# A change to a kernel

A Trainium2 kernel in raw Bass for eight cores. Each change is traced through the code before it is run; then its result is given, and at the end why.

## The inputs

From the reference program:

~~~python
kernel_name = 'mk_seq_preln_d1_jaxref_1024_b41d9e'
def setup_inputs(seed: int = 0):
    np.random.seed(seed)
    _w = jnp.asarray
    def _L0_attn_setup():
        import jax, jax.numpy as jnp
        import numpy as np
        BLOCK = 1024
        def _block_cumsum_flat(x):
            shape = x.shape
            flat = x.reshape(-1, BLOCK)
            y = jnp.cumsum(flat, axis=-1)
            return y.reshape(shape)
        key = jax.random.key(seed)
        k1, k2, k3 = jax.random.split(key, 3)
        b, s, h = (8, 4096, 1024)
        x = jax.random.normal(k1, (b, s, h), dtype=jnp.float32)
        bound = 1.0 / np.sqrt(h)
        W = jax.random.uniform(k2, (h, h), dtype=jnp.float32, minval=-bound, maxval=bound)
        bias = jax.random.uniform(k3, (h,), dtype=jnp.float32, minval=-bound, maxval=bound)
        return {'x': x, 'W': W, 'bias': bias}
    _L0_attn_in = _L0_attn_setup()
    def _L0_ffn_setup():
        import jax, jax.numpy as jnp
        import numpy as np
        D_IN, D_HID = (1024, 4096)
        def _ternary(key, shape):
            return jax.random.randint(key, shape, -1, 2).astype(jnp.float32)
        def _tlin(x, w, s):
            return jnp.einsum('bsi,oi->bso', x, w) * s
        key = jax.random.key(seed)
        ks = jax.random.split(key, 12)
        inv = lambda fan: 1.0 / np.sqrt(fan).astype(np.float32)
        return {'x': jax.random.normal(ks[0], (4, 2048, D_IN), dtype=jnp.float32), 'w1_w': _ternary(ks[1], (D_HID, D_IN)), 'w1_s': jax.random.uniform(ks[2], (D_HID,), dtype=jnp.float32) * inv(D_IN), 'w2_w': _ternary(ks[3], (D_HID, D_IN)), 'w2_s': jax.random.uniform(ks[4], (D_HID,), dtype=jnp.float32) * inv(D_IN), 'h1_w': _ternary(ks[5], (D_HID, D_HID)), 'h1_s': jax.random.uniform(ks[6], (D_HID,), dtype=jnp.float32) * inv(D_HID), 'h2_w': _ternary(ks[7], (D_HID, D_HID)), 'h2_s': jax.random.uniform(ks[8], (D_HID,), dtype=jnp.float32) * inv(D_HID), 'w3_w': _ternary(ks[9], (D_IN, D_HID)), 'w3_s': jax.random.uniform(ks[10], (D_IN,), dtype=jnp.float32) * inv(D_HID)}
    _L0_ffn_in = _L0_ffn_setup()
    _d = {
        "L0_attn_x": _L0_attn_in["x"],
        "L0_attn_W": _L0_attn_in["W"],
        "L0_attn_bias": _L0_attn_in["bias"],
        "L0_ffn_w1_w": _L0_ffn_in["w1_w"],
        "L0_ffn_w1_s": _L0_ffn_in["w1_s"],
        "L0_ffn_w2_w": _L0_ffn_in["w2_w"],
        "L0_ffn_w2_s": _L0_ffn_in["w2_s"],
        "L0_ffn_h1_w": _L0_ffn_in["h1_w"],
        "L0_ffn_h1_s": _L0_ffn_in["h1_s"],
        "L0_ffn_h2_w": _L0_ffn_in["h2_w"],
        "L0_ffn_h2_s": _L0_ffn_in["h2_s"],
        "L0_ffn_w3_w": _L0_ffn_in["w3_w"],
        "L0_ffn_w3_s": _L0_ffn_in["w3_s"],
    }
    _x0 = _d["L0_attn_x"]
    _d["L0_attn_x"] = jax.random.normal(jax.random.fold_in(jax.random.key(seed), 1), (8, 2048, 1024), dtype=_x0.dtype)
    del _x0
    return _d
~~~

## The kernel

This version passes the check below. Parts that the changes do not touch are left out, as marked.

~~~python
import numpy as np
import ml_dtypes
import concourse.bass as bass
import concourse.mybir as mybir
from contextlib import ExitStack
from concourse.bass_utils import run_bass_kernel_spmd
BF16NP = ml_dtypes.bfloat16
F32 = mybir.dt.float32
BF16 = mybir.dt.bfloat16
AF = mybir.ActivationFunctionType
ALU = mybir.AluOpType
ADD, SUB, MUL = ALU.add, ALU.subtract, ALU.mult
P = 128
C = 1024
HT = 512
NCH = 2
TPC = NCH * C
# ... lines 18 to 24 left out
SECOND_BANK = (5, 4)
NU = 52
NQ = 44
def first(n):
    return n % NU in (16, 32, 48)
def order_of(n):
    return ORDER_FIRST if first(n) else ORDER
def opener(n, p):
    return (OPENS_FIRST if first(n) else OPENS)[p]
def layer_of(i):
    return "w12" if i < 16 else "h1" if i < 32 else "h2" if i < 48 else "w3"
def group_of(n):
    c, i = divmod(n, NU)
    return NQ * c + (i // 2 if i < 16 else i - 8)
def last_unit(q):
    c, g = divmod(q, NQ)
    return NU * c + (2 * g + 1 if g < 8 else g + 8)
def doubled(n):
    c, i = divmod(n, NU)
    return (NU + 16) * c + (2 * (i + 1) if i < 16 else 16 + i + 1)
def pairs_upto(n):
    c, i = divmod(n, NU)
    return 16 * c + min(i + 1, 16)
def hidden_upto(n):
    c, i = divmod(n, NU)
    return 32 * c + max(0, min(i + 1, 48) - 16)
def outs_upto(n):
    c, i = divmod(n, NU)
    return 4 * c + max(0, i + 1 - 48)
def plain_upto(n):
    return n + 1 - outs_upto(n)
PLACES = {}
for _c, _first in ((0, dict(B11=1, B21=8, B22=3, B12=2, T1=2, T3=0, T2=5, T4=6, X=4, XT=7)),
                   (1, dict(B11=1, B21=2, B22=3, B12=8, T1=8, T3=4, T2=7, T4=6, X=5, XT=0))):
    PLACES[_c, "h1"] = dict(_first, free=(_first["X"], _first["XT"]))
    for _l, _n in (("h1", "h2"), ("h2", "w3")):
        _o = PLACES[_c, _l]
        PLACES[_c, _n] = dict(B11=_o["free"][0], B21=_o["free"][1], B12=_o["B11"], T1=_o["B11"], B22=_o["T2"],
                              T3=_o["T1"], T2=_o["B21"], T4=_o["T3"], free=(_o["B22"], _o["T4"]))
# ... lines 64 to 76 left out
NEXT = {"w12": "h1", "h1": "h2", "h2": "w3"}
RHS = {1: "B11", 2: "B21", 3: "B22", 4: "T4", 5: "T1", 6: "T2", 7: "T3"}
def tensor_order():
# ... lines 80 to 84 left out
    for n in range(NCH * NU):
        out += [("P", n, p) for p in order_of(n)]
# ... lines 87 to 89 left out
PE_AT = {k: i + 1 for i, k in enumerate(tensor_order())}
CHAINS = [k for k in tensor_order() if k[0] not in ("P", "H") or (k[0] == "H" and k[1:] not in ((0, 0), (0, 1), (0, 2)))
          or (k[0] == "P" and opener(k[1], k[2]) == k[2])]
CHAIN_AT = {k: i for i, k in enumerate(CHAINS)}
for _o in range(3):
    CHAIN_AT["H", 0, _o] = CHAIN_AT["H0", _o]
def build_nc():
    nc = bass.Bass("TRN2", target_bir_lowering=False)
    def din(name, shape, dt=F32):
        return nc.dram_tensor(name, shape, dt, kind="ExternalInput").ap()
# ... lines 100 to 111 left out
    ones_d = din("ones", [P, P], BF16)
    outT = nc.dram_tensor("outT", [1024, TPC], F32, kind="ExternalOutput").ap()
    x1d = nc.dram_tensor("x1d", [1024, TPC], F32, kind="Internal").ap()
    xnd = nc.dram_tensor("xnd", [P, 8192], BF16, kind="Internal").ap()
    sp12 = nc.dram_tensor("sp12", [P, 8192], BF16, kind="Internal").ap()
    sp22 = nc.dram_tensor("sp22", [P, 8192], BF16, kind="Internal").ap()
    with ExitStack() as stack:
        ec = stack.enter_context
        def sb(name, n, dt):
            return ec(nc.sbuf_tensor(name, [P, n], dt))
        def sem(name):
            return ec(nc.semaphore(name))
        sl = [sb("sl%d" % i, 8192, BF16) for i in range(9)]
# ... lines 125 to 130 stand in the diff
        sh1_sb = sb("sh1_sb", 32, F32)
        sh2_sb = sb("sh2_sb", 32, F32)
        s3_sb = sb("s3_sb", 8, F32)
        bias_sb = sb("bias_sb", 8, F32)
        cst = sb("cst", 3, F32)
        ps = [ec(nc.psum_tensor("ps%d" % i, [P, C], F32)) for i in range(4)]
        s_const, s_brow = sem("s_const"), sem("s_brow")
        s_wl = [sem("s_wl%d" % i) for i in range(ND)]
        s_x0l = [[sem("s_x0l%d_%d" % (h, i)) for i in range(ND)] for h in range(2)]
        s_x1l = [sem("s_x1l%d" % i) for i in range(ND)]
        s_x1 = [sem("s_x1_%d" % c) for c in range(NCH)]
        s_xnst, s_xnld = sem("s_xnst"), sem("s_xnld")
        s_w = [[sem("s_w%d_%d" % (i, b)) for b in range(4)] for i in range(2)]
        s_st12 = [sem("s_st12_%d" % i) for i in range(2)]
        s_st22 = [sem("s_st22_%d" % i) for i in range(2)]
        s_b12 = [sem("s_b12_%d" % i) for i in range(2)]
        s_b22 = [sem("s_b22_%d" % i) for i in range(2)]
        s_rx = [sem("s_rx%d" % i) for i in range(4)]
        s_out = [sem("s_out%d" % i) for i in range(4)]
        s_pe = sem("s_pe")
        v_set, v_bsum, v_wcum, v_bias = sem("v_set"), sem("v_bsum"), sem("v_wcum"), sem("v_bias")
        v_xbf, v_var, v_xc, v_xn = sem("v_xbf"), sem("v_var"), sem("v_xc"), sem("v_xn")
        v_t, v_x1 = sem("v_t"), sem("v_x1")
        v_S = {k: sem("v_S%d" % k) for k in (1, 2, 3, 4)}
        v_T = {k: sem("v_T%d" % k) for k in (1, 2, 3, 4)}
        v_X = {k: sem("v_X%d" % k) for k in (1, 2, 3, 4)}
        v_uD = sem("v_uD")
        v_u2, v_q, v_c22, v_c12, v_c21 = sem("v_u2"), sem("v_q"), sem("v_c22"), sem("v_c12"), sem("v_c21")
        v_r12, v_r21, v_r22 = sem("v_r12"), sem("v_r21"), sem("v_r22")
        e_c11 = sem("e_c11")
        a_sq, a_cast, a_mbf, a_msq = sem("a_sq"), sem("a_cast"), sem("a_mbf"), sem("a_msq")
        a_ln, a_exp = sem("a_ln"), sem("a_exp")
        a_s1, a_s1s = sem("a_s1"), sem("a_s1s")
        a_c22, a_c12, a_c21 = sem("a_c22"), sem("a_c12"), sem("a_c21")
        g_u0, g_u1 = sem("g_u0"), sem("g_u1")
        block = ec(nc.Block())
        def f32(t, lo, n):
            return t[:, lo // 2: lo // 2 + 2 * n].bitcast(F32)
        def x_t(c, i):
            return f32(sl[2 * c + i // 4], 4096 * (i % 4), C)
        def w_raw(i):
            return f32(sl[4 + i // 4], 4096 * (i % 4), C)
        def w_cum(i):
            return sl[6][:, i * C:(i + 1) * C]
        def xbf(c, i):
            return sl[7 + c][:, i * C:(i + 1) * C]
        def xb2(c, i):
            return sl[4 + c][:, i * C:(i + 1) * C]
        def sq(k, c, i):
            t = {(1, 0): raw[1], (1, 1): raw[0], (2, 0): raw[1], (2, 1): sl[0]}[k, c]
            return t[:, i * C:(i + 1) * C]
        def half(ap, h):
            return ap[:, h * HT:(h + 1) * HT]
        def msq(k, c, h):
            return f32(sl[8], 8192 + 2048 * h, HT) if (k, c) == (2, 1) else tmp[:, 2048 + 512 * h: 2560 + 512 * h]
        def var(k, c, h):
            if (k, c) == (2, 1):
                return f32(sl[8], 12288 + 2048 * h, HT)
            lo = C * (k == 1 and c == 1) + HT * h
            return tmp[:, lo:lo + HT]
        def root1(c):
            return tmp[:, C * c: C * c + C]
        mbf = tmp[:, 3072:3584].bitcast(BF16)
        rbf = (tmp[:, 3584:4096].bitcast(BF16), sl[7][:, 7168:8192])
        ones_row = sums[:, 0:C]
# ... lines 196 to 201 left out
        def lhs(q, p):
            if p in (1, 2, 4, 7):
                return blk(q, {1: 0, 2: 1, 7: 2, 4: 3}[p])
            return ssum({5: 1, 6: 2, 3: 4}[p])
        def x_blk(c, i, h, k0=0, k1=4):
            t = sl[PLACES[c, "h1"]["X"]]
            return t[:, (4 * i + k0) * C: (4 * i + k1) * C].rearrange("p (k t) -> p k t", t=C)[:, :, h * HT:(h + 1) * HT]
        def x_sum(c, k):
            t = sl[PLACES[c, "h1"]["XT"]]
            j = {2: 0, 3: 1, 4: 2}[k]
            return t[:, j * 2048:(j + 1) * 2048]
        def x_sum3(c, k):
            return x_sum(c, k).rearrange("p (k t) -> p k t", t=HT)
        def rhs_first(c, p, k):
            if p in (1, 2, 3, 5):
                i, h = {1: (0, 0), 2: (1, 0), 3: (1, 1), 5: (0, 1)}[p]
                return sl[PLACES[c, "h1"]["X"]][:, (4 * i + k) * C + h * HT: (4 * i + k) * C + (h + 1) * HT]
            return x_sum(c, {6: 2, 7: 3, 4: 4}[p])[:, k * HT:(k + 1) * HT]
        def opnd(c, layer, name, k0, k1=None):
            t = sl[PLACES[c, layer][name]]
            return t[:, k0 * HT:(k0 + 1 if k1 is None else k1) * HT]
        def big(c, j):
            return f32(sl[PLACES[c, "h1"]["T4"]], 4096 * j, C)
        def s1_big(c):
            return big(c, 0)
        def s1s_big(c):
            return big(c, 1)
        def u2_big(c):
            return big(c, 2)
        def q_big(c):
            return big(c, 3)
        c21_big, c22_big = tmp[:, 0:1024], tmp[:, 1024:2048]
        gate0 = tmp[:, 2048:2560].bitcast(BF16)
        gate1 = tmp[:, 2560:3072].bitcast(BF16)
        def stage12(k):
            return tmp[:, 256 * (k % 2): 256 * (k % 2) + 256].bitcast(BF16)
# ... lines 238 to 245 stand in the diff
            return bank(("P", n, opener(n, p)))
        def one_bank(n, p):
            return half(bank_of(n, p), 1 if first(n) and p in SECOND_BANK else 0)
        def read_out(key):
            if key[0] == "BIAS":
                return v_bias, 1
            if key[0] == "LN":
                return v_var, ln_no(*key[1:])
            if key[0] == "H0":
                return v_x1, key[1] + 1
            if key[0] == "H":
                return v_x1, 8 * key[1] + key[2] + 1
            n, p = key[1], key[2]
# ... lines 259 to 262 left out
            if p == 3:
                return v_c22, doubled(n)
# ... lines 265 to 274 left out
        def _(e):
# ... lines 276 to 278 left out
            for h in range(2):
                for i in range(ND):
                    e.dma_start(out=half(x_t(0, i), h), in_=xT[i * P:(i + 1) * P, h * HT:(h + 1) * HT]
                                ).then_inc(s_x0l[h][i], 16)
            for i in range(ND):
                e.dma_start(out=x_t(1, i), in_=xT[i * P:(i + 1) * P, C:2 * C]).then_inc(s_x1l[i], 16)
            for c in range(NCH):
                for i in range(ND):
                    e.wait_ge(v_x1, ND * c + i + 1)
                    e.dma_start(out=x1d[i * P:(i + 1) * P, c * C:(c + 1) * C], in_=x_t(c, i)).then_inc(s_x1[c], 16)
            e.wait_ge(v_xn, 16)
            e.dma_start(out=xnd, in_=sl[5][:, :]).then_inc(s_xnst, 16)
            def spill(n, k):
                c, i = divmod(n, NU)
                j = (i - 16) % 16
                m = hidden_upto(n)
                if j < 15:
                    e.wait_ge(a_c22, m)
                    e.dma_start(out=sp22[:, j * HT:(j + 1) * HT], in_=stage22(k)).then_inc(s_st22[k % 2], 16)
                    e.wait_ge(a_c12, m + 2 * pairs_upto(n))
                    e.dma_start(out=sp12[:, j * HT:(j + 1) * HT], in_=stage12(k)).then_inc(s_st12[k % 2], 16)
                    return
                nxt = NEXT[layer_of(i)]
                done = 15 * (m // 16)
                for t in range(2):
                    e.wait_ge(s_st12[t], 16 * ((done + 1 - t) // 2))
                e.wait_ge(s_pe, PE_AT["P", n, 1])
                for t, (k0, k1) in enumerate(SPILL_PARTS):
                    e.dma_start(out=opnd(c, nxt, "B12", k0, k1), in_=sp12[:, k0 * HT:k1 * HT]).then_inc(s_b12[t], 16)
                for t in range(2):
                    e.wait_ge(s_st22[t], 16 * ((done + 1 - t) // 2))
                e.wait_ge(s_pe, PE_AT["P", n, 6])
                for t, (k0, k1) in enumerate(SPILL_PARTS):
                    e.dma_start(out=opnd(c, nxt, "B22", k0, k1), in_=sp22[:, k0 * HT:k1 * HT]).then_inc(s_b22[t], 16)
            k = 0
            for c in range(NCH):
                for i in range(16, 48):
                    n = NU * c + i
                    spill(n, k)
                    k += i % 16 < 15
                    if i == 31:
                        for t in range(2):
                            e.wait_ge(s_b12[t], 16 * (2 * c + 1))
                            e.wait_ge(s_b22[t], 16 * (2 * c + 1))
                    if i == 47 and c == 0:
# ... lines 324 to 349 stand in the diff
                        e.wait_ge(ready, cnt)
                        e.dma_start(out=outT[o * P:(o + 1) * P, c * C + h * HT: c * C + (h + 1) * HT], in_=t
                                    ).then_inc(s_out[b], 16)
            for b in range(4):
                e.wait_ge(s_out[b], 16 * 8)
        @block.gpsimd
        def _(e):
            def load(q, b):
                c, g = divmod(q, NQ)
                src, r = (w12, g) if g < 8 else (h1w, g - 8) if g < 24 else (h2w, g - 24) if g < 40 else (w3w, g - 40)
                r = 4 * r + b
                e.dma_start(out=blk(q, b), in_=src[r * P:(r + 1) * P, :]).then_inc(s_w[q % 2][b], 16)
# ... lines 362 to 378 left out
            for c in range(NCH):
                for p in range(16):
                    n = NU * c + p
                    if n == 0:
                        e.wait_ge(s_x1[0], 128)
                        e.wait_ge(s_x1[1], 128)
                    e.wait_ge(v_c22, doubled(n))
                    e.wait_ge(a_c12, hidden_upto(n) + 2 * pairs_upto(n))
                    for h, name in enumerate(("B12", "B22")):
                        e.tensor_tensor(opnd(c, "h1", name, p), half(gate1, h), half(c22_big, h), MUL).then_inc(g_u1, 1)
                    e.wait_ge(v_c21, doubled(n))
                    for h, name in enumerate(("B11", "B21")):
                        e.tensor_tensor(opnd(c, "h1", name, p), half(gate0, h), half(c21_big, h), MUL).then_inc(g_u0, 1)
                    if p % 2 == 1:
                        refill(NQ * c + p // 2)
                for i in range(16, NU):
                    refill(group_of(NU * c + i))
        @block.tensor
        def _(e):
# ... lines 398 to 437 left out
                m.then_inc(s_pe, 1)
            def weights_ready(n, p):
                q = group_of(n)
                if p in (1, 2, 4):
                    e.wait_ge(s_w[q % 2][{1: 0, 2: 1, 4: 3}[p]], 16 * (q // 2 + 1))
                else:
                    e.wait_ge(v_S[{5: 1, 6: 2, 7: 3, 3: 4}[p]], q + 1)
            def chain_ready(n, p):
                if p == opener(n, p):
                    wait_banks(("P", n, p))
                elif first(n) and p in SECOND_BANK:
                    pass
# ... lines 450 to 456 stand in the diff
                    e.wait_ge(v_q, doubled(n))
                else:
                    e.wait_ge(v_c22, doubled(n))
            def first_layer(c, pr):
                n = NU * c + pr
                q = group_of(n)
                for p in ORDER:
                    weights_ready(n, p)
                    chain_ready(n, p)
                    if pr == 0 and p in (1, 2, 3):
                        if c == 0:
                            e.wait_ge(v_xn, ND)
                        else:
                            e.wait_ge(s_xnld, 16)
                    elif pr == 0:
                        e.wait_ge(v_X[{5: 1, 6: 2, 7: 3, 4: 4}[p]], c + 1)
                    for h in range(2):
                        for k in range(4):
                            j = ((2 * (pr % 2) + h) * 4 + k) * P
                            m = e.matmul(half(bank_of(n, p), h), lhs(q, p)[:, j:j + P], rhs_first(c, p, k),
                                         start=(p == opener(n, p) and k == 0), stop=(k == 3), skip_group_check=True)
                    m.then_inc(s_pe, 1)
            def operand_ready(n, p, k):
                c, i = divmod(n, NU)
                l = (i - 16) // 16
                if p == 4:
                    if k in (0, 8):
                        e.wait_ge(v_T[4], T_NO[4, c, l, k + 8])
                elif l == 0:
                    if k in (0, 15):
                        if p in (1, 2, 3):
                            e.wait_ge(g_u1 if p == 3 else g_u0, 2 * (16 * c + max(k + 1, 15)))
                        else:
                            t = {5: 1, 6: 2, 7: 3}[p]
                            e.wait_ge(v_T[t], T_NO[t, c, 0, max(k + 1, 15)])
                elif p == 1:
                    if k == 0:
                        e.wait_ge(e_c11, doubled(n - 1))
                elif p == 2:
                    if k in (0, 15):
                        e.wait_ge(a_c21, 32 * c + 16 * l - (k == 0))
                elif p == 3:
                    if k in (0, 8):
                        e.wait_ge(s_b22[k // 8], 16 * (2 * c + l))
                    if k == 15:
                        e.wait_ge(a_c22, 32 * c + 16 * l)
                elif p == 6:
                    if k in (0, 8):
                        e.wait_ge(v_T[2], T_NO[2, c, l, k + 8])
# ... lines 506 to 525 stand in the diff
                if o == 2:
                    norm(1, 0, 1)
                wait_banks(("H0", o))
                attn_half(0, o, 0)
            for o in range(3):
                attn_half(0, o, 1)
            for o in range(3, 6):
                attn(0, o)
            norm(1, 1, 0)
            norm(1, 1, 1)
            attn(0, 6)
            attn(0, 7)
            attn(1, 0)
# ... lines 539 to 543 left out
            for c in range(NCH):
# ... lines 545 to 549 left out
                for i in range(16, NU):
                    unit(NU * c + i)
        @block.vector
        def _(e):
            def variance(k, c, h):
                e.wait_ge(a_msq, ln_no(k, c, h))
                e.scalar_tensor_tensor(var(k, c, h), half(bank(("LN", k, c, h)), 1), INV_D, msq(k, c, h), MUL, SUB
# ... lines 557 to 574 left out
            def residual(c, o):
# ... lines 576 to 581 left out
                e.tensor_tensor(h[:, :], h[:, :], root1(c), MUL).then_inc(v_t, 1)
                e.wait_ge(v_t, ND * c + o + 1)
                e.scalar_tensor_tensor(x_t(c, o), h[:, :], bias_sb[:, o:o + 1], x_t(c, o), ADD, ADD).then_inc(v_x1, 1)
            def weight_sum(q, k):
# ... lines 586 to 593 left out
                elif k == 2:
# ... lines 595 to 599 left out
                elif k == 3:
# ... lines 601 to 609 left out
            def x_sums(c):
                if c == 0:
                    e.wait_ge(v_xn, 8)
                else:
                    e.wait_ge(s_xnld, 16)
# ... lines 615 to 620 left out
            def t3(c, layer, k0, k1):
                e.tensor_tensor(opnd(c, layer, "T3", k0, k1), opnd(c, layer, "B22", k0, k1),
                                opnd(c, layer, "B12", k0, k1), SUB).then_inc(v_T[3], 1)
            def t2(c, layer, k0, k1, no):
                e.wait_ge(v_T[3], no)
                e.tensor_tensor(opnd(c, layer, "T2", k0, k1), opnd(c, layer, "T3", k0, k1),
                                opnd(c, layer, "B11", k0, k1), ADD).then_inc(v_T[2], 1)
            def t1(c, layer, k0, k1):
                e.tensor_tensor(opnd(c, layer, "T1", k0, k1), opnd(c, layer, "B12", k0, k1),
                                opnd(c, layer, "B11", k0, k1), SUB).then_inc(v_T[1], 1)
            def t4(c, l):
                layer = ("h1", "h2", "w3")[l]
                for k0, k1 in ((0, 8), (8, 16)):
                    e.tensor_tensor(opnd(c, layer, "T4", k0, k1), opnd(c, layer, "B21", k0, k1),
                                    opnd(c, layer, "T2", k0, k1), SUB).then_inc(v_T[4], 1)
            def scale2(pr, h):
                return s2_sb[:, 2 * pr + h: 2 * pr + h + 1]
            def first_layer(c, pr):
                n = NU * c + pr
                A, B, D = bank_of(n, 1), bank_of(n, 6), bank_of(n, 5)
                e.wait_ge(s_pe, PE_AT["P", n, 6])
                e.wait_ge(a_s1, plain_upto(n))
                if n:
                    e.wait_ge(a_c12, hidden_upto(n - 1) + 2 * pairs_upto(n - 1))
                e.tensor_tensor(u2_big(c), B[:, :], s1_big(c), ADD).then_inc(v_u2, 1)
# ... lines 646 to 652 stand in the diff
                if pr % 2 == 0:
                    weight_sum(group_of(n), 4)
                else:
                    weight_sum(group_of(n) + 1, 1)
                    weight_sum(group_of(n) + 1, 2)
                e.wait_ge(s_pe, PE_AT["P", n, 7])
                e.wait_ge(v_q, doubled(n))
                if n:
                    e.wait_ge(g_u1, 2 * pairs_upto(n - 1))
                if pr == 0 and c:
                    for b in range(4):
                        e.wait_ge(s_out[b], 64)
                for h in range(2):
                    e.scalar_tensor_tensor(half(c22_big, h), half(B, h), scale2(pr, h), half(q_big(c), h),
                                           MUL, ADD).then_inc(v_c22, 1)
                e.wait_ge(s_pe, PE_AT["P", n, 3])
                e.wait_ge(v_u2, n + 1)
                e.tensor_tensor(u2_big(c), D[:, :], u2_big(c), ADD).then_inc(v_c12, 1)
                e.wait_ge(s_pe, PE_AT["P", n, 4])
                if n:
                    e.wait_ge(g_u0, 2 * pairs_upto(n - 1))
                for h in range(2):
                    e.scalar_tensor_tensor(half(c21_big, h), half(B, h), scale2(pr, h), half(s1s_big(c), h),
                                           MUL, ADD).then_inc(v_c21, 1)
                if pr == 15:
                    weight_sum(group_of(n) + 1, 4)
                    weight_sum(group_of(n) + 1, 3)
# ... lines 680 to 683 left out
            def hidden_sums(c, k0, k1):
                e.wait_ge(g_u1, 2 * (16 * c + k1))
                e.wait_ge(g_u0, 2 * (16 * c + k1))
                if k0 == 0 and c == 0:
                    e.wait_ge(s_xnst, 16)
                    e.wait_ge(s_pe, PE_AT["LN", 2, 1, 1])
                t3(c, "h1", k0, k1)
                t2(c, "h1", k0, k1, T_NO[3, c, 0, k1])
                t1(c, "h1", k0, k1)
            def hidden(n):
                c, i = divmod(n, NU)
                B, D = one_bank(n, 6), one_bank(n, 5)
                q = group_of(n)
                nxt, l = NEXT[layer_of(i)], i // 16
                m = hidden_upto(n)
# ... lines 699 to 701 left out
                e.wait_ge(a_c12, m - 1 + 2 * pairs_upto(n))
                e.tensor_tensor(u2_h, B, s1_h, ADD).then_inc(v_u2, 1)
# ... lines 704 to 706 left out
                e.wait_ge(a_c22, m - 1)
                e.tensor_tensor(q_h, D, s1_h, ADD).then_inc(v_q, 1)
# ... lines 709 to 713 left out
                e.wait_ge(v_q, doubled(n))
                e.tensor_tensor(q_h, B, q_h, ADD).then_inc(v_c22, 1)
# ... lines 716 to 720 left out
                e.wait_ge(v_u2, n + 1)
                e.tensor_tensor(u2_h, D, u2_h, ADD).then_inc(v_c12, 1)
# ... lines 723 to 728 left out
                e.tensor_tensor(s1_h, B, s1_h, ADD).then_inc(v_c21, 1)
                if last:
                    e.wait_ge(a_c22, m)
                    e.wait_ge(a_c12, m + 2 * pairs_upto(n))
                    t3(c, nxt, 15, 16)
                    e.wait_ge(e_c11, doubled(n))
                    t2(c, nxt, 0, 8, T_NO[3, c, l, 8])
                    t2(c, nxt, 8, 16, T_NO[3, c, l, 16])
                    t1(c, nxt, 0, 16)
            def hidden_first(n):
                c, i = divmod(n, NU)
                B, B2, D, D2 = (one_bank(n, p) for p in (6, 4, 3, 5))
                q = group_of(n)
                l = (i - 16) // 16
                m = hidden_upto(n)
                e.wait_ge(s_pe, PE_AT["P", n, 6])
                e.wait_ge(a_s1, plain_upto(n))
                e.wait_ge(a_c12, m - 1 + 2 * pairs_upto(n))
                e.tensor_tensor(u2_h, B, s1_h, ADD).then_inc(v_u2, 1)
                e.wait_ge(v_u2, n + 1)
                e.tensor_tensor(u2_h, D, u2_h, ADD).then_inc(v_uD, 1)
# ... lines 750 to 759 left out
                e.tensor_tensor(s1_h, B, s1_h, ADD).then_inc(v_q, 1)
                e.wait_ge(v_q, doubled(n))
                if i == 16:
                    e.wait_ge(g_u1, 2 * pairs_upto(n))
                if m > 1:
                    e.wait_ge(a_c22, m - 1)
                e.tensor_tensor(q_h, D2, s1_h, ADD).then_inc(v_c22, 1)
                weight_sum(q + 1, 1)
                weight_sum(q + 1, 2)
                e.wait_ge(s_pe, PE_AT["P", n, 4])
                e.wait_ge(v_c22, doubled(n))
                e.tensor_tensor(s1_h, B2, s1_h, ADD).then_inc(v_c21, 1)
            def outputs(n):
# ... lines 773 to 790 stand in the diff
                e.wait_ge(s_pe, PE_AT["P", n, 2])
                e.wait_ge(s_rx[0], w)
# ... lines 793 to 804 stand in the diff
                e.wait_ge(s_pe, PE_AT["P", n, 3])
                e.wait_ge(v_r12, outs_upto(n))
                e.scalar_tensor_tensor(x12, D, sa, x12, MUL, ADD).then_inc(v_c12, 1)
                e.wait_ge(s_pe, PE_AT["P", n, 4])
                e.wait_ge(v_r21, outs_upto(n))
                e.scalar_tensor_tensor(x21, B, sb_, x21, MUL, ADD).then_inc(v_c21, 1)
                if c == 0 and j == 1:
                    x_sums(1)
# ... lines 813 to 825 stand in the diff
                e.wait_ge(v_T[2], T_NO[2, c, 2, 16])
                t4(c, 2)
                e.wait_ge(s_rx[0], w)
# ... lines 829 to 847 stand in the diff
                e.wait_ge(v_r21, outs_upto(n))
                e.scalar_tensor_tensor(x21, B2, sb_, x21, MUL, ADD).then_inc(v_c21, 1)
            e.memset(cst[:, 0:1], EPS)
            e.memset(cst[:, 1:2], -0.5)
            e.memset(cst[:, 2:3], 1.0)
            e.memset(ones_row, 1.0).then_inc(v_set, 1)
            e.wait_ge(v_set, 1)
            e.wait_ge(s_brow, 16)
            e.tensor_tensor_scan(bsum, ones_row[0:1, :], brow, 0.0, MUL, ADD).then_inc(v_bsum, 1)
            for i in range(ND):
                e.wait_ge(s_wl[i], 16)
                e.tensor_tensor_scan(w_cum(i), ones_row, w_raw(i), 0.0, MUL, ADD).then_inc(v_wcum, 1)
            for i in range(ND):
# ... lines 861 to 907 left out
            for c in range(NCH):
# ... lines 909 to 918 left out
                for i in range(16, NU):
                    n = NU * c + i
                    if i in (16, 32):
                        hidden_first(n)
                    elif i < 48:
                        hidden(n)
                    elif i == 48:
# ... lines 926 to 929 left out
        def _(e):
            for dst, src in ((ones_sb, ones_d), (s1_sb, s1c), (s2_sb, s2c), (sh1_sb, sh1c), (sh2_sb, sh2c), (s3_sb, s3c)):
# ... lines 932 to 938 left out
            def cast2(c, o):
                e.wait_ge(v_x1, ND * c + o + 1)
                e.activation(xb2(c, o), x_t(c, o), AF.Copy).then_inc(a_cast, 1)
                square(2, c, o)
            def mean_of(k, c, h):
# ... lines 944 to 947 left out
                e.activation(half(mbf, h), S, AF.Copy, scale=INV_D).then_inc(a_mbf, 1)
                e.activation(msq(k, c, h), S, AF.Square, scale=INV_D).then_inc(a_msq, 1)
            def root(k, c, h):
# ... lines 951 to 954 left out
                e.activation(v if k == 1 else half(rbf[c], h), v, AF.Exp, scale=cst[:, 1:2]).then_inc(a_exp, 1)
            def first_layer(c, pr):
                n = NU * c + pr
                A = bank_of(n, 1)
                e.wait_ge(s_pe, PE_AT["P", n, 1])
                if n:
                    e.wait_ge(v_u2, n)
                    e.wait_ge(v_c21, doubled(n - 1))
                e.activation(s1_big(c), A[:, :], AF.Copy).then_inc(a_s1, 1)
                for h in range(2):
                    e.activation(half(s1s_big(c), h), half(A, h), AF.Copy,
                                 scale=s2_sb[:, 2 * pr + h: 2 * pr + h + 1]).then_inc(a_s1s, 1)
                e.wait_ge(s_pe, PE_AT["P", n, 2])
                if n:
                    e.wait_ge(g_u0, 2 * pairs_upto(n - 1))
                for h in range(2):
                    e.activation(half(gate0, h), half(A, h), AF.Silu,
                                 scale=s1_sb[:, 2 * pr + h: 2 * pr + h + 1]).then_inc(e_c11, 1)
                e.wait_ge(v_c12, n + 1)
                if n:
                    e.wait_ge(g_u1, 2 * pairs_upto(n - 1))
                for h in range(2):
                    e.activation(half(gate1, h), half(u2_big(c), h), AF.Silu,
                                 scale=s1_sb[:, 2 * pr + h: 2 * pr + h + 1]).then_inc(a_c12, 1)
            def hidden(n, k):
                c, i = divmod(n, NU)
                j = i % 16
                nxt = NEXT[layer_of(i)]
                A = one_bank(n, 1)
# ... lines 984 to 986 left out
                if hidden_upto(n) > 1:
                    e.wait_ge(a_c21, hidden_upto(n) - 1)
                e.activation(s1_h, A, AF.Copy).then_inc(a_s1, 1)
                e.wait_ge(s_pe, PE_AT["P", n, 2])
                e.activation(opnd(c, nxt, "B11", j), A, AF.Gelu, scale=lo).then_inc(e_c11, 1)
                e.wait_ge(v_c22, doubled(n))
                if i == 16:
                    e.wait_ge(g_u0, 32 * (c + 1))
                if j < 15 and k >= 2:
                    e.wait_ge(s_st22[k % 2], 16 * (k // 2))
                e.activation(stage22(k) if j < 15 else opnd(c, nxt, "B22", 15), q_h, AF.Gelu, scale=hi).then_inc(a_c22, 1)
                e.wait_ge(v_c12, n + 1)
                if j < 15 and k >= 2:
                    e.wait_ge(s_st12[k % 2], 16 * (k // 2))
                e.activation(stage12(k) if j < 15 else opnd(c, nxt, "B12", 15), u2_h, AF.Gelu, scale=lo).then_inc(a_c12, 1)
                e.wait_ge(v_c21, doubled(n))
                e.activation(opnd(c, nxt, "B21", j), s1_h, AF.Gelu, scale=hi).then_inc(a_c21, 1)
            def outputs(n):
                j = n % NU - 48
# ... lines 1006 to 1013 stand in the diff
            for i in range(ND):
                square_half(i, 1)
            root(1, 0, 0)
            for i in range(2):
                e.wait_ge(s_x1l[i], 16)
                square(1, 1, i)
            mean_of(1, 0, 1)
            root(1, 0, 1)
            for i in range(2, ND):
                e.wait_ge(s_x1l[i], 16)
                square(1, 1, i)
            e.wait_ge(s_pe, PE_AT["LN", 1, 0, 1])
# ... lines 1026 to 1037 left out
            e.wait_ge(s_x1[0], 128)
# ... lines 1039 to 1042 left out
            for c in range(NCH):
# ... lines 1044 to 1054 left out
                for i in range(16, 48):
                    hidden(NU * c + i, k)
                    k += i % 16 < 15
                for i in range(48, NU):
                    outputs(NU * c + i)
    return nc
_NC_CACHE = None
def kernel(L0_attn_x, L0_attn_W, L0_attn_bias,
# ... lines 1063 to 1072 left out
    for r, w in enumerate((L0_ffn_w1_w, L0_ffn_w2_w)):
# ... lines 1074 to 1097 left out
~~~

## The check

Each version is built for the chip and then run in the instruction-level simulator with its race detector on. The run must end, and the outputs must be finite and agree with the reference within bounds. A version can fail by a data race, a semaphore race, a deadlock, NaN or inf, wrong values, a read of memory that it has not written, or a refusal by the build. The simulator fills memory that was never written with NaN and refuses most reads of bytes that still belong to an earlier tile. The race detector takes semaphore waits and drains, with what follows from them, as order. Queue order serves between TensorE's matmuls and transposes, except in the row-tile case below; on another engine it does not order a compute instruction's write after an earlier compute instruction's read, whatever the distance. It also counts as data races, when nothing orders them, two engines on one PSUM bank and 32-partition quadrant, reads included; two matmuls from different row tiles of one tiling mode into one bank and quadrant; and two Pool instructions in which different Q7 cores both read or both write the same 16 partitions, the cores being counted from each operand's start partition. A wait on an engine's compute instruction covers its earlier compute instructions. Most reads of SBUF or PSUM bytes last written under another tensor's name are refused, padding included.

## Change 1, to the kernel above

~~~diff
--- before.py
+++ after.py
@@ -125,6 +125,7 @@
         raw = [sb("raw%d" % i, 8192, BF16) for i in range(2)]
         sums = sb("sums", 3 * 2048, BF16)
         tmp = sb("tmp", 4096, F32)
+        x_more = sb("x_more", HT, F32)
         ones_sb = sb("ones_sb", P, BF16)
         s1_sb = sb("s1_sb", 32, F32)
         s2_sb = sb("s2_sb", 32, F32)
@@ -238,8 +239,12 @@
         def stage22(k):
             return tmp[:, 512 + 256 * (k % 2): 512 + 256 * (k % 2) + 256].bitcast(BF16)
         q_h, s1_h, u2_h = tmp[:, 1024:1536], tmp[:, 3072:3584], tmp[:, 3584:4096]
-        x11, x12, x21, x22 = (tmp[:, 512 * j: 512 * j + 512] for j in range(4))
-        s1a, s1b, u2_o, q_o = (tmp[:, 2048 + 512 * j: 2560 + 512 * j] for j in range(4))
+        def x_blocks(c, j):
+            if j % 2 == 0:
+                return [tmp[:, 512 * b: 512 * b + 512] for b in range(4)]
+            t = sl[PLACES[c, "w3"]["free"][1]]
+            return [x_more[:, :], tmp[:, 2560:3072], f32(t, 12288, HT), f32(t, 14336, HT)]
+        s1_o, u2_o, q_o = tmp[:, 2048:2560], tmp[:, 3072:3584], tmp[:, 3584:4096]
         def bank(key):
             return ps[CHAIN_AT[key] % 4]
         def bank_of(n, p):
@@ -324,26 +329,31 @@
                         for t in range(2):
                             e.wait_ge(s_b12[t], 32)
                             e.wait_ge(s_b22[t], 32)
-                for j in range(4):
-                    n = NU * c + 48 + j
-                    for b, (t, oh, h) in enumerate(((x11, 0, 0), (x12, 0, 1), (x21, 1, 0), (x22, 1, 1))):
-                        if j == 0:
-                            if b == 0:
-                                e.wait_ge(a_c22, hidden_upto(n))
-                                for c2 in range(c + 1):
-                                    e.wait_ge(s_x1[c2], 128)
-                                for t2 in range(2):
-                                    e.wait_ge(s_st12[t2], 16 * 15 * (c + 1))
-                                    e.wait_ge(s_st22[t2], 16 * 15 * (c + 1))
-                        else:
-                            e.wait_ge(s_out[b], 16 * (4 * c + j))
+                def load_residual(j):
+                    for b, (t, oh, h) in enumerate(zip(x_blocks(c, j), (0, 0, 1, 1), (0, 1, 0, 1))):
                         o = 4 * oh + j
                         e.dma_start(out=t, in_=x1d[o * P:(o + 1) * P, c * C + h * HT: c * C + (h + 1) * HT]
                                     ).then_inc(s_rx[b], 16)
-                    if j == 0 and c == 0:
-                        e.wait_ge(s_xnst, 16)
-                        e.wait_ge(s_pe, PE_AT["P", NU - 5, 4])
-                        e.dma_start(out=sl[PLACES[1, "h1"]["X"]][:, :], in_=xnd).then_inc(s_xnld, 16)
+                for j in range(4):
+                    n = NU * c + 48 + j
+                    if j == 0:
+                        e.wait_ge(a_c22, hidden_upto(n))
+                        for c2 in range(c + 1):
+                            e.wait_ge(s_x1[c2], 128)
+                        for t2 in range(2):
+                            e.wait_ge(s_st12[t2], 16 * 15 * (c + 1))
+                            e.wait_ge(s_st22[t2], 16 * 15 * (c + 1))
+                        load_residual(0)
+                        e.wait_ge(s_pe, PE_AT["P", n - 1, 4])
+                        load_residual(1)
+                        if c == 0:
+                            e.wait_ge(s_xnst, 16)
+                            e.dma_start(out=sl[PLACES[1, "h1"]["X"]][:, :], in_=xnd).then_inc(s_xnld, 16)
+                    elif j < 3:
+                        for b in range(4):
+                            e.wait_ge(s_out[b], 16 * (4 * c + j))
+                        load_residual(j + 1)
+                    x11, x12, x21, x22 = x_blocks(c, j)
                     for b, t, oh, h, ready, cnt in ((0, x11, 0, 0, e_c11, doubled(n)), (3, x22, 1, 1, v_c22, doubled(n)),
                                                     (1, x12, 0, 1, v_c12, n + 1), (2, x21, 1, 0, v_c21, doubled(n))):
                         o = 4 * oh + j
@@ -450,7 +460,7 @@
                 elif p == 2:
                     e.wait_ge(a_s1, plain_upto(n))
                     if layer_of(n % NU) in ("w12", "w3"):
-                        e.wait_ge(a_s1s, 2 * (pairs_upto(n) + outs_upto(n)))
+                        e.wait_ge(a_s1s, 2 * pairs_upto(n) + outs_upto(n))
                 elif p == 7:
                     e.wait_ge(v_u2, n + 1)
                 elif p == 3:
@@ -506,20 +516,30 @@
                 elif k == 0:
                     t = {5: 1, 7: 3}[p]
                     e.wait_ge(v_T[t], T_NO[t, c, l, 16])
+            def product(n, p, ks):
+                c, i = divmod(n, NU)
+                for k in ks:
+                    if first(n):
+                        operand_ready(n, p, k)
+                    opens = p == opener(n, p) or (first(n) and p in SECOND_BANK)
+                    m = e.matmul(one_bank(n, p), lhs(group_of(n), p)[:, k * P:(k + 1) * P],
+                                 opnd(c, layer_of(i), RHS[p], k),
+                                 start=(opens and k == 0), stop=(k == 15), skip_group_check=True)
+                return m
             def unit(n):
-                c, i = divmod(n, NU)
-                q = group_of(n)
-                for p in order_of(n):
+                products = order_of(n)
+                if n % NU == 16:
+                    for p in (1, 3):
+                        weights_ready(n, p)
+                        chain_ready(n, p)
+                        product(n, p, range(15))
+                    for p in (1, 3):
+                        product(n, p, [15]).then_inc(s_pe, 1)
+                    products = products[2:]
+                for p in products:
                     weights_ready(n, p)
                     chain_ready(n, p)
-                    for k in range(16):
-                        if first(n):
-                            operand_ready(n, p, k)
-                        opens = p == opener(n, p) or (first(n) and p in SECOND_BANK)
-                        m = e.matmul(one_bank(n, p), lhs(q, p)[:, k * P:(k + 1) * P],
-                                     opnd(c, layer_of(i), RHS[p], k),
-                                     start=(opens and k == 0), stop=(k == 15), skip_group_check=True)
-                    m.then_inc(s_pe, 1)
+                    product(n, p, range(16)).then_inc(s_pe, 1)
             bias_columns()
             norm(1, 0, 0)
             for o in range(3):
@@ -646,7 +666,7 @@
                 if pr % 2 == 0:
                     weight_sum(group_of(n), 3)
                 e.wait_ge(s_pe, PE_AT["P", n, 5])
-                e.wait_ge(a_s1s, 2 * (pairs_upto(n) + outs_upto(n)))
+                e.wait_ge(a_s1s, 2 * pairs_upto(n) + outs_upto(n))
                 for h in range(2):
                     e.scalar_tensor_tensor(half(q_big(c), h), half(D, h), scale2(pr, h), half(s1s_big(c), h),
                                            MUL, ADD).then_inc(v_q, 1)
@@ -773,18 +793,19 @@
                 c, i = divmod(n, NU)
                 j = i - 48
                 A, B, D = (one_bank(n, p) for p in (1, 6, 5))
+                x11, x12, x21, x22 = x_blocks(c, j)
                 sa, sb_ = s3_sb[:, j:j + 1], s3_sb[:, 4 + j:5 + j]
                 w = 16 * (4 * c + j + 1)
                 q = group_of(n)
                 e.wait_ge(s_pe, PE_AT["P", n, 6])
-                e.wait_ge(a_s1s, 2 * (pairs_upto(n) + outs_upto(n)))
+                e.wait_ge(a_s1s, 2 * pairs_upto(n) + outs_upto(n))
                 e.wait_ge(v_c12, n)
-                e.scalar_tensor_tensor(u2_o, B, sa, s1a, MUL, ADD).then_inc(v_u2, 1)
+                e.tensor_tensor(u2_o, B, s1_o, ADD).then_inc(v_u2, 1)
                 weight_sum(q, 3)
                 weight_sum(q, 4)
                 e.wait_ge(s_pe, PE_AT["P", n, 5])
                 e.wait_ge(v_c22, doubled(n - 1))
-                e.scalar_tensor_tensor(q_o, D, sb_, s1b, MUL, ADD).then_inc(v_q, 1)
+                e.tensor_tensor(q_o, D, s1_o, ADD).then_inc(v_q, 1)
                 if q + 1 < NCH * NQ:
                     weight_sum(q + 1, 1)
                     weight_sum(q + 1, 2)
@@ -793,12 +814,12 @@
                 e.scalar_tensor_tensor(x11, A, sa, x11, MUL, ADD).then_inc(e_c11, 1)
                 e.wait_ge(s_rx[3], w)
                 e.wait_ge(v_q, doubled(n))
-                e.tensor_tensor(x22, x22, q_o, ADD).then_inc(v_r22, 1)
+                e.scalar_tensor_tensor(x22, q_o, sb_, x22, MUL, ADD).then_inc(v_r22, 1)
                 e.wait_ge(s_rx[1], w)
                 e.wait_ge(v_u2, n + 1)
-                e.tensor_tensor(x12, x12, u2_o, ADD).then_inc(v_r12, 1)
+                e.scalar_tensor_tensor(x12, u2_o, sa, x12, MUL, ADD).then_inc(v_r12, 1)
                 e.wait_ge(s_rx[2], w)
-                e.tensor_tensor(x21, x21, s1b, ADD).then_inc(v_r21, 1)
+                e.scalar_tensor_tensor(x21, s1_o, sb_, x21, MUL, ADD).then_inc(v_r21, 1)
                 e.wait_ge(s_pe, PE_AT["P", n, 7])
                 e.wait_ge(v_r22, outs_upto(n))
                 e.scalar_tensor_tensor(x22, B, sb_, x22, MUL, ADD).then_inc(v_c22, 1)
@@ -813,13 +834,14 @@
             def outputs_first(n):
                 c, i = divmod(n, NU)
                 A, B, B2, D, D2 = (one_bank(n, p) for p in (1, 6, 4, 3, 5))
+                x11, x12, x21, x22 = x_blocks(c, 0)
                 sa, sb_ = s3_sb[:, 0:1], s3_sb[:, 4:5]
                 w = 16 * (4 * c + 1)
                 q = group_of(n)
                 e.wait_ge(s_pe, PE_AT["P", n, 6])
-                e.wait_ge(a_s1s, 2 * (pairs_upto(n) + outs_upto(n)))
+                e.wait_ge(a_s1s, 2 * pairs_upto(n) + outs_upto(n))
                 e.wait_ge(a_c12, hidden_upto(n) + 2 * pairs_upto(n))
-                e.scalar_tensor_tensor(u2_o, B, sa, s1a, MUL, ADD).then_inc(v_u2, 1)
+                e.tensor_tensor(u2_o, B, s1_o, ADD).then_inc(v_u2, 1)
                 e.wait_ge(s_rx[1], w)
                 e.scalar_tensor_tensor(x12, D, sa, x12, MUL, ADD).then_inc(v_uD, 1)
                 e.wait_ge(a_c21, hidden_upto(n))
@@ -829,19 +851,19 @@
                 e.scalar_tensor_tensor(x11, A, sa, x11, MUL, ADD).then_inc(e_c11, 1)
                 e.wait_ge(v_u2, n + 1)
                 e.wait_ge(v_uD, 3 * (c + 1))
-                e.tensor_tensor(x12, x12, u2_o, ADD).then_inc(v_r12, 1)
+                e.scalar_tensor_tensor(x12, u2_o, sa, x12, MUL, ADD).then_inc(v_r12, 1)
                 e.wait_ge(s_pe, PE_AT["P", n, 5])
                 e.wait_ge(v_r12, outs_upto(n))
                 e.scalar_tensor_tensor(x12, D2, sa, x12, MUL, ADD).then_inc(v_c12, 1)
                 e.wait_ge(s_rx[3], w)
                 e.scalar_tensor_tensor(x22, D2, sb_, x22, MUL, ADD).then_inc(v_r22, 1)
                 e.wait_ge(s_pe, PE_AT["P", n, 7])
-                e.scalar_tensor_tensor(q_o, B, sb_, s1b, MUL, ADD).then_inc(v_q, 1)
+                e.tensor_tensor(q_o, B, s1_o, ADD).then_inc(v_q, 1)
                 e.wait_ge(v_q, doubled(n))
                 e.wait_ge(v_r22, outs_upto(n))
-                e.tensor_tensor(x22, x22, q_o, ADD).then_inc(v_c22, 1)
+                e.scalar_tensor_tensor(x22, q_o, sb_, x22, MUL, ADD).then_inc(v_c22, 1)
                 e.wait_ge(s_rx[2], w)
-                e.tensor_tensor(x21, x21, q_o, ADD).then_inc(v_r21, 1)
+                e.scalar_tensor_tensor(x21, q_o, sb_, x21, MUL, ADD).then_inc(v_r21, 1)
                 weight_sum(q + 1, 1)
                 weight_sum(q + 1, 2)
                 e.wait_ge(s_pe, PE_AT["P", n, 4])
@@ -1006,8 +1028,7 @@
                 A = one_bank(n, 1)
                 e.wait_ge(s_pe, PE_AT["P", n, 1])
                 e.wait_ge(v_c21, doubled(n - 1))
-                e.activation(s1a, A, AF.Copy, scale=s3_sb[:, j:j + 1]).then_inc(a_s1s, 1)
-                e.activation(s1b, A, AF.Copy, scale=s3_sb[:, 4 + j:5 + j]).then_inc(a_s1s, 1)
+                e.activation(s1_o, A, AF.Copy).then_inc(a_s1s, 1)
             for i in range(ND):
                 square_half(i, 0)
             mean_of(1, 0, 0)
~~~

### Trace

1. The diff, hunk by hunk.
 - Adds `x_more`, 512 fp32 (2 KiB per partition).
 - `x_blocks(c, j)`: even j uses `tmp[:, 0:2048]`. Odd j uses `x_more`, `tmp[:, 2560:3072]` and the top 4 KiB of `sl[PLACES[c,"w3"]["free"][1]]`. `s1_o`, `u2_o`, `q_o` become `tmp` 2048, 3072 and 3584.
 - The sync queue issues `load_residual(0)`, then `load_residual(1)`, and later `load_residual(j + 1)`, all on `s_rx[b]`. The `xnd` load follows.
 - `a_s1s` counts change to `2 * pairs_upto(n) + outs_upto(n)` in four places.
 - `product`/`unit`: units with `n % NU == 16` interleave products 1 and 3.
 - `outputs`, `outputs_first` on Vector, and ACT `outputs`: the scale moves from the ACT copy to the final adds.

2. Slots. For c=0, h1 has free (4, 7). h2 then has B11=4, B21=7, B22=5, T4=0 and free (3, 6). w3 has B11=3, B21=6, B12=4, B22=8, T3=1, T2=7, T4=2 and free (5, 0), so the odd blocks use `sl[0]` bytes 12288 to 16383. That ends exactly at the tile's 16384 bytes. `sl[0]` is h2's T4, last read by unit 47's product 4, and `e.wait_ge(s_pe, PE_AT["P", n - 1, 4])` with n=48 covers it.

3. Does `x_sums(1)`, run at c=0, j=1, overwrite those blocks? For c=1, XT is slot 0, and `x_sum` uses columns `j*2048` for j = 0, 1, 2, which is bytes 0 to 12287. The blocks start at 12288, so they are disjoint. Later `sl[0]` holds B21 of h2 for c=1, first written at unit 68. Vector's `e.wait_ge(s_out[b], 64)` at pair 0 of c=1 precedes that. For c=1, w3's free[1] is slot 4, h2's T4, covered the same way by unit 99.

4. `tmp[:, 2560:3072]` was `gate1`, last read by Pool. `hidden_first` waits `e.wait_ge(g_u1, 2 * pairs_upto(n))` before `v_c22`; ACT follows to `a_c22`, which the sync queue waits on before any load. Ordered.

5. `u2_o` now lies on the old `s1_h`, read by ACT in unit 47's `a_c21`. Vector waits for `a_s1s` of unit 48, a later ACT compute instruction, and a wait on an engine's compute instruction covers its earlier compute instructions. `q_o` lies on `u2_h`, read for `a_c12`, which `outputs_first` waits on explicitly. `s1_o` lies on `gate0`; ACT's `e.wait_ge(g_u0, 32 * (c + 1))` at i=16 closes it. In later units ACT's rewrite of `s1_o` waits `v_c21` of the previous unit, which follows all Vector reads of it.

6. Counts of `a_s1s`. At n=48: 32 + 1 = 33, and ACT has made 32 + 1. At n=52: 34 + 4 = 38, and ACT has made 32 + 4 + 2 = 38. They agree, and no printed wait keeps the old formula.

7. Arithmetic. In `outputs`, x12 gets sa·(p6 + s1) and then sa·D. x21 gets sb·s1 and then sb·B, where B has gathered p6 + p7 + p4. x22 gets sb·(D + s1) and then sb·B. In `outputs_first`, q_o = B + s1 is scaled by sb into both x22 and x21, and B2 is added to x21 later. These equal the old sums. The operands are one PSUM input plus SBUF, or SBUF only with a [P,1] scalar, so they are legal.

8. The split unit. Products 1 and 3 run k = 0 to 14 each, then k = 15 each; the increments go 1 then 3. `products[2:]` is right if ORDER_FIRST begins with 1, 3; that line is left out. Each is a separate accumulation; `start` is true only at k=0. The operand waits at k=0 and k=15 still occur: `2 * (16 * c + max(k + 1, 15))` gives 30 and 32 for c=0. No wait depends on a result of the same unit's later products.

9. `s_rx`. Vector waits `w = 16 * (4 * c + j + 1)`: 16 for j=0, 32 for j=1. In the old code, load j waited `e.wait_ge(s_out[b], 16 * (4 * c + j))`. The store of j−1 is issued only after Vector consumed load j−1, so at most one load was outstanding on each `s_rx[b]`. That order is gone for j=1: can two loads now be in flight on one semaphore?

10. Trip j=0, c=0: `load_residual(0)` issues four DMAs, each `.then_inc(s_rx[b], 16)`. The only thing before `load_residual(1)` is the wait for unit 47's product 4 on the PE. Unit 47 neither reads the residual blocks nor waits on `s_rx`, so nothing shows load 0 complete. Both may be outstanding on `s_rx[b]` while Vector waits `e.wait_ge(s_rx[1], w)` with w=16. Both are on the sync queue, but the Trainium skill's DMA page says that completion is not FIFO per issuing engine. It also says that two in-flight DMAs sharing a semaphore can let a wait for the first pass on the second's early engine increments. So the 16 can be met by increments of different DMAs.

11. Does a later line restore order? At j=1, `load_residual(2)` waits `s_out[b]` ≥ 16, the store of j=0, so load 0 is done. At c=1 the pattern of step 10 repeats with 80. Elsewhere concurrent DMAs have their own semaphore (`s_x0l[h][i]`, `s_wl[i]`, `s_x1l[i]`, two parities of `s_st12`) or are waited on only at the total (`s_x1[c]` at 128).

12. `s_out` for comparison: at j=3 nothing waits for store 2 before store 3 is issued, so two may be outstanding. However, the next waits are the totals, 64 in Vector and 128 at the end, which need every increment. No mixed wait there.

13. Weighing: buffers, counts and arithmetic hold. The unclosed fault is the shared `s_rx[b]` with two residual loads outstanding, met first at unit 48 where 16 is awaited while load 1 may add to the same semaphore. It follows from the lack of order, so a detector sees it whatever the timing. It would also leave the block reads unordered with the DMA writes, but the root is the ambiguous wait. The forecast is a semaphore race.

Verdict before the run: it fails with a semaphore race (chance of passing: 10 in 100).

### Result

The version failed with a semaphore race.

~~~text
SemaphoreRace: DVE (I-15189) waits for semaphore $155 s_rx1 >= 16, which can be met by SP (I-268) (incremented it to 16) and also by SP (I-273) (incremented it to 32): on hardware the wait may pass after either.
~~~

## Trying a fix

Step 10 found it. DVE's wait on `s_rx1` for 16 is unit 48's `e.wait_ge(s_rx[1], w)`; the two SP increments, to 16 and to 32, come from `load_residual(0)` and `load_residual(1)`. Step 11 shows the same slip at c=1. A repair can give two outstanding loads different semaphores and recount the waits.

~~~diff
--- before.py
+++ after.py
@@ -147,5 +147,5 @@
         s_b12 = [sem("s_b12_%d" % i) for i in range(2)]
         s_b22 = [sem("s_b22_%d" % i) for i in range(2)]
-        s_rx = [sem("s_rx%d" % i) for i in range(4)]
+        s_rxl = [[sem("s_rx%d_%d" % (t, i)) for i in range(4)] for t in range(2)]
         s_out = [sem("s_out%d" % i) for i in range(4)]
         s_pe = sem("s_pe")
@@ -334,5 +334,5 @@
                         o = 4 * oh + j
                         e.dma_start(out=t, in_=x1d[o * P:(o + 1) * P, c * C + h * HT: c * C + (h + 1) * HT]
-                                    ).then_inc(s_rx[b], 16)
+                                    ).then_inc(s_rxl[j % 2][b], 16)
                 for j in range(4):
                     n = NU * c + 48 + j
@@ -796,5 +796,6 @@
                 x11, x12, x21, x22 = x_blocks(c, j)
                 sa, sb_ = s3_sb[:, j:j + 1], s3_sb[:, 4 + j:5 + j]
-                w = 16 * (4 * c + j + 1)
+                s_rx = s_rxl[j % 2]
+                w = 16 * (2 * c + j // 2 + 1)
                 q = group_of(n)
                 e.wait_ge(s_pe, PE_AT["P", n, 6])
@@ -837,5 +838,6 @@
                 x11, x12, x21, x22 = x_blocks(c, 0)
                 sa, sb_ = s3_sb[:, 0:1], s3_sb[:, 4:5]
-                w = 16 * (4 * c + 1)
+                s_rx = s_rxl[0]
+                w = 16 * (2 * c + 1)
                 q = group_of(n)
                 e.wait_ge(s_pe, PE_AT["P", n, 6])
~~~

Loads j and j + 1 now use different semaphores. Load j + 1 follows load j - 1 on its own only after store j - 1 finished, hence after Vector's wait. Each parity takes two loads per chunk: 16 and 32 for c=0, 48 and 64 for c=1. Four more semaphores should fit within the 256 on the core, of which some are reserved. The remaining risk is a fault hidden by the first, in the reused blocks or the split unit; the traced orders make that unlikely. Chance of passing: 88 in 100.

The patched version passed the check.

The run confirms that separate parity sets and the recounted waits suffice for the checker; the patched version was not run on a chip. The patch cures the fault: it adds no wait, and the early residual load stays. It gives up four more semaphores, and the build accepted them. Between chunks, load 0 of c=1 is held by SP's `a_c22` wait, which the forecast left out. No run tested either set's waits alone, and the printed code shows no other place to mend.

## Why change 1 failed

Between DMAs that share a semaphore, an increment that a `wait_ge` does not count is safe only if it is ordered after that wait or after the increments that the wait counted. The Trainium skill's "DMA: Bandwidth & Descriptors" gives the reason and reports stale partitions seen on trn2. Before the change, load j, for j from 1 on, started only after `e.wait_ge(s_out[b], 16 * (4 * c + j))`; store j−1 follows Vector's use of load j−1.

The trace in hindsight. The forecast before the run was right. Step 10 decided it, and it holds. The first run stopped at unit 48, so step 11's pair at c=1 follows from the code; the patched version covers it. Step 8 (`ORDER_FIRST` beginning 1, 3, and separate accumulation) and step 7 (B having gathered p6, p7 and p4) rested on left-out lines. The patched version keeps both arrangements and passes, so the result supports them.

To carry over. When a change prefetches one more load by dropping a wait on the previous round's store, check whether two DMAs can now be outstanding on one semaphore that is waited on at the first one's count.
